# A change to a kernel

A Trainium2 kernel in raw Bass. Each change is traced through the code before it is run; then its result is given, and at the end why.

## The inputs

From the reference program:

~~~python
kernel_name = 'mk_pixart_seq_d2_seqx_r4_36a305'
~~~

The reference program's inputs, by name, type and shape:

~~~text
x: float32 [8, 256, 256]
cond_1024: float32 [8, 256]
ctx_768: float32 [8, 120, 192]
L0_xcond_ln1_w: float32 [256]
L0_xcond_ln1_b: float32 [256]
L0_xcond_g1_w: float32 [256, 256]
L0_xcond_g1_b: float32 [256]
L0_xcond_b1_w: float32 [256, 256]
L0_xcond_b1_b: float32 [256]
L0_xcond_ln2_w: float32 [256]
L0_xcond_ln2_b: float32 [256]
L0_xcond_g2_w: float32 [256, 256]
L0_xcond_g2_b: float32 [256]
L0_xcond_b2_w: float32 [256, 256]
L0_xcond_b2_b: float32 [256]
L0_xcond_sa_wq: float32 [256, 1024]
L0_xcond_sa_wkv: float32 [256, 2048]
L0_xcond_sa_wo: float32 [1024, 256]
L0_xcond_sa_bo: float32 [256]
L0_xcond_ca_lnc_w: float32 [192]
L0_xcond_ca_lnc_b: float32 [192]
L0_xcond_ca_wq: float32 [256, 1024]
L0_xcond_ca_wkv: float32 [192, 2048]
L0_xcond_ca_wo: float32 [1024, 256]
L0_xcond_ca_bo: float32 [256]
L0_xcond_ff_w1: float32 [256, 1024]
L0_xcond_ff_b1: float32 [1024]
L0_xcond_ff_w2: float32 [1024, 256]
L0_xcond_ff_b2: float32 [256]
L1_xcond_W_ada: float32 [256, 1536]
L1_xcond_b_ada: float32 [1536]
L1_xcond_W_qkv: float32 [256, 768]
L1_xcond_b_qkv: float32 [768]
L1_xcond_W_proj: float32 [256, 256]
L1_xcond_b_proj: float32 [256]
L1_xcond_W_ctx: float32 [192, 256]
L1_xcond_b_ctx: float32 [256]
L1_xcond_W_q: float32 [256, 256]
L1_xcond_W_k: float32 [256, 256]
L1_xcond_W_v: float32 [256, 256]
L1_xcond_W_out: float32 [256, 256]
L1_xcond_b_out: float32 [256]
L1_xcond_W_fc1: float32 [256, 1024]
L1_xcond_b_fc1: float32 [1024]
L1_xcond_W_fc2: float32 [1024, 256]
L1_xcond_b_fc2: float32 [256]
~~~

## The kernel

This version passes the check below. Parts that the changes do not touch are left out, as marked.

~~~python
from contextlib import ExitStack
import numpy as np
import concourse.bass as bass
from concourse import mybir
F32 = mybir.dt.float32
F16 = mybir.dt.float16
ALU = mybir.AluOpType
ACT = mybir.ActivationFunctionType
AX_X = mybir.AxisListType.X
P = 128
NB, N, D = 8, 256, 256
KD = D // P
TT = N // P
H = 16
NC, DC = 120, 192
TURNS = NB // 2
HI, LO = 0, 1
PARTS = ((HI, HI), (HI, LO), (LO, HI))
W_SCALE = 64.0
P_SCALE = 1024.0
CHUNK = 1024
COLS = {}
def _columns():
    at = 0
    for name, c in (("ln1_w", 2), ("ln1_b", 2), ("ln2_w", 2), ("ln2_b", 2), ("g1_b", 2), ("b1_b", 2),
                    ("g2_b", 2), ("b2_b", 2), ("lnc_w", 2), ("lnc_b", 2), ("ff_b1", 8), ("b_ada", 12),
                    ("b_qk", 4), ("b_ctx", 2), ("b_fc1", 8)):
        COLS[name] = at
        at += c
    return at
NCOLS = _columns()
class Stage:
    def __init__(self, nc, ctx, index, name, kind, coef, eps, DH=0, cross=False, rope=False, gelu=None, order=0):
        self.index, self.name, self.kind, self.coef, self.eps = index, name, kind, coef, eps
        self.cross, self.rope, self.gelu, self.order = cross, rope, gelu, order
        self.att = kind == "att"
        def sem(what):
            return ctx.enter_context(nc.semaphore(f"{name}_{what}"))
        if self.att:
            self.DH = DH
            self.NK = NC if cross else N
            self.KP = NC if cross else P
            self.KT = self.NK // self.KP
            self.TH = P // DH
            self.M = H * DH // P
            self.HU = 4 if cross else 2
            self.HG = 256 // DH
            self.NG = H // self.HG
            self.UI = self.HG // self.HU
            self.U = self.NG * TT * self.UI
            self.NO = self.NG * TT
            self.ahead = 4 if cross else 6
            self.NQK = self.M
            self.NV = (2 * self.KT) if DH == 64 else 1
            self.s_ready = sem("s_ready")
            self.max_ready = sem("max_ready")
            self.p_ready = sem("p_ready")
            self.pt_ready = sem("pt_ready")
            self.pt_hi = sem("pt_hi")
            self.pt_copied = sem("pt_copied")
            self.av_done = sem("av_done")
            self.rinv_ready = sem("rinv_ready")
            self.o_ready = sem("o_ready")
            self.oT_hi = sem("oT_hi")
            self.oT_done = sem("oT_done")
            self.v_hi = sem("v_hi")
            self.v_ready = sem("v_ready")
            self.vbias = DH == 16 and not cross
            if self.vbias:
                self.v_raw = sem("v_raw")
            self.qk_raw = sem("qk_raw")
            self.qk_out = sem("qk_out")
            if rope:
                self.rope_step = sem("rope_step")
            if cross:
                self.ctx_in = [sem(f"ctx_in{k}") for k in (0, 1)]
                self.chat_ready = sem("chat_ready")
                self.c_f32 = sem("c_f32")
                self.c_hi = sem("c_hi")
                self.cT_ready = sem("cT_ready")
                if rope:
                    self.ctx_stats = sem("ctx_stats")
                    self.ctx_sums = sem("ctx_sums")
                    self.ctx_veps = sem("ctx_veps")
                    self.ctx_rstd = sem("ctx_rstd")
                else:
                    self.c_raw = sem("c_raw")
        else:
            self.g_f32 = sem("g_f32")
            self.g_hi = sem("g_hi")
            self.g_ready = sem("g_ready")
    def stats(self, whose):
        return [(whose, w, 0) for w in ["LN"] + ["CN"] * self.cross]
    def norms(self):
        return [("next", w, 0) for w in ["LX"] + ["CX"] * self.cross]
    def inputs(self):
        return [("next", w, j) for w, j in [("LNT", 0)] + [("CT", 0)] * self.cross
                + [("CP", 0)] * (self.cross and not self.rope)
                + ([("QK", j) for j in range(self.NQK)] if self.att else [])]
    def values(self):
        return [("next", "V", j) for j in range(self.NV)] if self.att else []
    def at_time(self, n):
        return [(what, n - lag) for what, lag in (("S", 0), ("T", 2), ("E", 0), ("AV", 4)) if 0 <= n - lag < self.U]
    def head(self):
        return [("next",) + s for n in range(self.ahead) for s in self.at_time(n)] if self.att else []
    def first_steps(self):
        return ([("next", "W", (self, c)) for c in range(self.chunks)] + self.stats("next") + self.norms()
                + self.inputs() + self.values() + self.stats("later") + self.head())
    def steps(self, nxt, later, heavy=None):
        split = [("own", "W", (heavy, c)) for c in range(heavy.chunks)] if heavy else []
        side = nxt.inputs() if nxt else []
        norms = nxt.norms() if nxt else []
        values = nxt.values() if nxt else []
        stats = later.stats("later") if later else []
        out = []
        if not self.att:
            out = [("own", "F1", 0)] + norms + [("own", "F1", j) for j in range(1, 4)] + side
            if nxt and nxt.att:
                return out + values + nxt.head() + [("own", "WO", 0)] + stats + split
            return out + [("own", "WO", 0)] + stats + split
        follows = nxt.ahead if nxt and nxt.att else 0
        first_side = self.ahead + 1
        last_side = self.U + (1 if nxt and nxt.att and nxt.rope else -1)
        slots = max(1, min(len(side), last_side - first_side))
        first_value = first_side + slots
        value_slots = max(self.U + 3, first_value + 1) - first_value
        end = self.U + max(4, follows)
        due = []
        for n in range(end):
            both = [("own",) + s for s in self.at_time(n)]
            if 0 <= n - self.U < follows:
                both += [("next",) + s for s in nxt.at_time(n - self.U)]
            main = [s for what in ("S", "T", "E") for s in both if s[1] == what]
            products = [s for s in both if s[1] == "AV"]
            if n >= self.ahead:
                out += main
                if n == self.ahead:
                    out += norms
                if n == self.U:
                    out += stats
                if split:
                    out.append(split.pop(0))
                if first_side <= n < first_side + slots:
                    k = n - first_side
                    out += side[k * len(side) // slots:(k + 1) * len(side) // slots]
                if first_value <= n < first_value + value_slots:
                    k = n - first_value
                    out += values[k * len(values) // value_slots:(k + 1) * len(values) // value_slots]
                while due and due[0][0] <= n:
                    out.append(("own", "OT", due.pop(0)[1]))
                out += products
            if 4 <= n < self.U + 4 and (n - 4) % self.UI == self.UI - 1:
                due.append((n + 2, (n - 4) // self.UI))
        out += [("own", "OT", n) for _, n in due]
        return out + [("own", "WO", 0)] + split
JOBS = ("LNT", "CT", "CP", "QK", "V", "OT", "F1", "WO")
def count_jobs(steps):
    return sum(s[1] in JOBS for s in steps)
def build(nc, x_dram, ctx_dram, condT, cols, ropes, rows, weights, out):
    with ExitStack() as ctx:
        def sb(name, shape, dtype=F32):
            return ctx.enter_context(nc.sbuf_tensor(name, shape, dtype))
        def sem(name):
            return ctx.enter_context(nc.semaphore(name))
        stages = [
            Stage(nc, ctx, 0, "sa0", "att", 0, 1e-5, DH=64, rope=True, order=0),
            Stage(nc, ctx, 1, "ca0", "att", 0, 1e-5, DH=64, cross=True, rope=True, order=1),
            Stage(nc, ctx, 2, "ff0", "ffn", 1, 1e-5, gelu=ACT.Gelu),
            Stage(nc, ctx, 3, "sa1", "att", 2, 1e-6, DH=16, order=2),
            Stage(nc, ctx, 4, "ca1", "att", 3, 1e-6, DH=16, cross=True, order=3),
            Stage(nc, ctx, 5, "ff1", "ffn", 4, 1e-6, gelu=ACT.Gelu_apprx_tanh),
        ]
        xs = [x_dram] + [nc.dram_tensor(f"x_after_{st.name}", [NB, N, D], F32, kind="Internal").ap()
                       for st in stages[:-1]] + [out]
        coef_dram = nc.dram_tensor("coefs", [5, NB, P, 4], F32, kind="Internal").ap()
        WSIZE = 8192
        wsplit = [sb(f"wsplit{k}", [P, 2, WSIZE], F16) for k in (0, 1)]
        wload = [sb(f"wload{k}", [P, CHUNK]) for k in (0, 1)]
        chunks = []
        for st in stages:
            pieces = {}
            for src, k, n, at in weights[st.index].values():
                for kt in range(k):
                    col_, rows_ = at + kt * n, min(P, src.shape[0] - kt * P)
                    pieces.setdefault(col_ // CHUNK, []).append(
                        (col_ % CHUNK, rows_, n, src[kt * P:kt * P + rows_, :]))
            chunks.append([pieces[c] for c in sorted(pieces)])
            st.chunks = len(pieces)
        colsb = sb("colsb", [P, NCOLS])
        condsb = sb("condsb", [P, KD, NB])
# ... lines 191 to 211 left out
        cRaw = sb("cRaw", [P, 2, 2, NC], F16)
        stats = sb("stats", [P, TT, 6])
        mv = sb("mv", [P, TT, 2])
        veps = sb("veps", [P, TT])
# ... lines 216 to 236 left out
        def bank(name):
            return ctx.enter_context(nc.psum_tensor(name, [P, 512], F32))
# ... lines 239 to 256 left out
        ln_rstd = sem("ln_rstd")
        xhat_ready = sem("xhat_ready")
        xb_ready = sem("xb_ready")
        h_f32 = sem("h_f32")
# ... lines 261 to 265 left out
        blank0 = sem("blank0")
        y_ready = sem("y_ready")
        pj_ready = sem("pj_ready")
        pj_free = [sem(f"pj_free{k}") for k in (0, 1)]
        mod_w = {name: kbd[name == "W_ada"][:, :, :].rearrange("p h n -> p (h n)") for name, *_ in weights["mod"]}
        def wview(st, name):
            k, n, at = weights[st.index][name][1:4]
            return wsplit[st.index % 2][:, :, at:at + k * n].rearrange("p s (k n) -> p s k n", k=k)
        def vview(t):
            st = t.st
            return vaug[t.par][:, :, 0:st.KT * H * (st.DH + 1)].rearrange("p s (t h d) -> p s t h d", t=st.KT, h=H)
        def kview(t):
            flat = kbd[t.par][:, :, :].rearrange("p h n -> p (h n)")
            return flat[:, 0:H * t.st.NK].rearrange("p (h n) -> p h n", h=H)
        class Batch:
            def __init__(self, st, i, par):
                self.st, self.i, self.par = st, i, par
                self.B = 2 * i + par
                self.G = 2 * i + (par + NB * st.index)
                self.GP = i + TURNS * st.index
        class Jobs:
            def __init__(self, i, per_turn, at):
                self.i, self.per_turn, self.at = i, per_turn, at
            def slot(self):
                j, self.at = self.at, self.at + 1
                return j % 2, self.i * (self.per_turn // 2) + j // 2, self.i * self.per_turn + j + 1
        def chunks_before(st, c):
            return sum(len(x) for x in chunks[:st.index]) + c
        def loads_before(st, c):
            g = chunks_before(st, c)
            flat = [x for stage_chunks in chunks for x in stage_chunks]
            return sum(len(x) for x in flat[g % 2:g:2])
        def walk(eng, run, enter, begin=None):
            enter(stages[0])
            jobs = Jobs(0, 0, 0)
            run(None, Batch(stages[0], 0, 0), Batch(stages[0], 0, 1), jobs, stages[0].first_steps())
            at = jobs.at
            for s, st in enumerate(stages):
                per = count_jobs(st.steps(st, st))
                if begin:
                    begin(st)
                with eng.Fori(0, TURNS - 1) as i:
                    run(Batch(st, i, 0), Batch(st, i, 1), Batch(st, i + 1, 0), Jobs(i, 2 * per, at),
                        st.steps(st, st))
                    run(Batch(st, i, 1), Batch(st, i + 1, 0), Batch(st, i + 1, 1), Jobs(i, 2 * per, at + per),
                        st.steps(st, st))
                at += (NB - 2) * per
                i = TURNS - 1
                nxt = stages[s + 1] if s + 1 < len(stages) else None
                first, second = (Batch(nxt, 0, 0), Batch(nxt, 0, 1)) if nxt else (None, None)
                run(Batch(st, i, 0), Batch(st, i, 1), first, Jobs(0, 0, at), st.steps(st, nxt, nxt))
                at += per
                if nxt:
                    enter(nxt)
                run(Batch(st, i, 1), first, second, Jobs(0, 0, at), st.steps(nxt, nxt))
                at += count_jobs(st.steps(nxt, nxt))
        block = ctx.enter_context(nc.Block())
        @block.sync
        def _(sp):
            sp.dma_start(colsb[:, :], cols).then_inc(param_in, 16)
            sp.dma_start(condsb[:, :, :], condT).then_inc(param_in, 16)
            sp.dma_start(ropesb[:, :, :], ropes).then_inc(param_in, 16)
            sp.dma_start(rowsb[:, :, :], rows.partition_broadcast(P)).then_inc(param_in, 16)
            for name, k, n, at, src in weights["mod"]:
                sp.dma_start(mod_w[name][:, at:at + k * n].rearrange("p (k n) -> p k n", k=k),
                             src.rearrange("(k p) n -> p k n", p=P)).then_inc(mod_w_in, 16)
            def load_x(t, b):
                st = t.st
                if not (st.index == 0 and b is t.par):
                    sp.wait_ge(xhat_ready, t.G - 1)
                    sp.wait_ge(xb_ready, t.G - 1)
                    sp.wait_ge(h_ready, t.G - 1)
                if st.index:
                    sp.wait_ge(stored[t.par], 16 * (t.GP - TURNS + 1) + 1)
                sp.dma_start(xt[t.par][:, :, :], xs[st.index][b].rearrange("(t p) d -> p t d", p=P))\
                    .then_inc(x_in[t.par], 16)
                sp.dma_start(coef[t.par][:, :], coef_dram[st.coef, b]).then_inc(x_in[t.par], 16)
                if st.cross:
                    if b is not t.par:
                        sp.wait_ge(st.chat_ready, t.B - 1)
                    sp.dma_start(ctxt[t.par][0:NC, :], ctx_dram[b]).then_inc(st.ctx_in[t.par], 16)
            def store_y(t, b):
                sp.wait_ge(y_ready, t.G + 1)
                sp.dma_start(xs[t.st.index + 1][b].rearrange("(t p) d -> p t d", p=P), yt[t.par][:, :, :])\
                    .then_inc(stored[t.par], 16)
            for par in (0, 1):
                sp.sem_inc(stored[par], 1)
            sp.wait_ge(coef_ready, 1)
# ... lines 354 to 357 left out
            for s, st in enumerate(stages):
                nxt = stages[s + 1] if s + 1 < len(stages) else None
                with sp.Fori(0, TURNS - 1) as i:
                    for par in (0, 1):
# ... lines 362 to 370 left out
        def _(pool):
# ... lines 372 to 378 left out
            g.memset(epsb[:, 1, :], stages[3].eps)
            g.memset(halfpow[:, :], -0.5).then_inc(ident_step, 1)
            pool.wait_ge(ident_step, 3)
            g.affine_select(out=ident[:, :], in_=ident[:, :], compare_op=ALU.not_equal, fill=1.0, base=0,
                            pattern=[[-1, P]], channel_multiplier=1).then_inc(ident_step, 1)
            g.affine_select(out=headmask[:, :], in_=headmask[:, :], compare_op=ALU.is_ge, fill=0.0, base=0,
                            pattern=[[-16, 8]], channel_multiplier=1).then_inc(ident_step, 1)
            pool.wait_ge(ident_step, 5)
            g.affine_select(out=headmask[:, :], in_=headmask[:, :], compare_op=ALU.is_ge, fill=0.0, base=15,
                            pattern=[[16, 8]], channel_multiplier=-1).then_inc(ident_step, 1)
            pool.wait_ge(ident_step, 6)
            def blank(st, par):
                t = Batch(st, 0, par)
                g.memset(kbd[par][:, :, :], 0.0)
                for kt in range(st.KT):
                    g.memset(vview(t)[:, HI, kt, :, st.DH], 1.0)
                    last = g.memset(vview(t)[:, LO, kt, :, st.DH], 0.0)
                last.then_inc(kv_blank, 1)
                pool.wait_ge(kv_blank, 2 * st.order + par + 1)
            def enter(st):
                if st.att:
                    if st.index:
                        pool.wait_ge(y_ready, NB * st.index - 1)
                    else:
                        pool.wait_ge(mod_mm, 1)
                    blank(st, 0)
                    if st.index == 0:
                        blank(st, 1)
            def norm_rstd(t):
                pool.wait_ge(ln_sums, t.G + 1)
                g.tensor_tensor(veps[:, :], mv[:, :, 1], epsb[:, t.st.index // 3, :], ALU.add)\
                    .then_inc(ln_veps, 1)
                pool.wait_ge(ln_veps, t.G + 1)
                g.tensor_tensor(rstd[:, :], veps[:, :], halfpow[:, :], ALU.pow).then_inc(ln_rstd, 1)
            def add_bias(t):
                pool.wait_ge(x_in[t.par], 32 * (t.GP + 1))
                pool.wait_ge(xhat_ready, t.G + 1)
                g.tensor_tensor(xb[t.par][:, :, :], xt[t.par][:, :, :],
                                rowsb[:, t.st.index, :].unsqueeze(1).to_broadcast([P, TT, D]), ALU.add)\
                    .then_inc(xb_ready, 1)
            def ctx_norm_rstd(t):
                st = t.st
                pool.wait_ge(st.ctx_sums, t.B + 1)
                g.tensor_tensor(cveps[0:NC, :], cmv[0:NC, 1:2], epsb[0:NC, 0, 0:1], ALU.add)\
                    .then_inc(st.ctx_veps, 1)
                pool.wait_ge(st.ctx_veps, t.B + 1)
                g.tensor_tensor(crstd[0:NC, :], cveps[0:NC, :], halfpow[0:NC, 0:1], ALU.pow)\
                    .then_inc(st.ctx_rstd, 1)
            def finish_qk(t, j):
                st, B = t.st, t.B
                kv = kview(t)
                if st.rope:
                    isk = j % 2
                    cols_ = st.NK if isk else N
                    m = 2 * (j // 2)
                    view = lambda buf: buf[:, 0:2 * cols_].rearrange("p (m n) -> p m n", m=2)
                    pool.wait_ge(st.qk_raw, B * st.NQK + j + 1)
                    sin = ropesb[:, 3 if isk else 1, 0:cols_].unsqueeze(1).to_broadcast([P, 2, cols_])
                    g.tensor_tensor(view(sh[j % 2]), view(sh[j % 2]), sin, ALU.mult).then_inc(st.rope_step, 1)
                    pool.wait_ge(st.rope_step, B * st.NQK + j + 1)
                    if not isk:
                        g.tensor_tensor(qT[t.par][:, m:m + 2, :], view(t1[j % 2]), view(sh[j % 2]), ALU.add)\
                            .then_inc(st.qk_out, 1)
                    else:
                        for hh in (0, 1):
                            r = slice(64 * hh, 64 * hh + 64)
                            dst = kv[r, 2 * m + hh:2 * m + 4:2, :]
                            last = g.tensor_tensor(dst, view(t1[j % 2])[r], view(sh[j % 2])[r], ALU.add)
                        last.then_inc(st.qk_out, 1)
                        pool.wait_ge(st.qk_out, B * st.NQK + j + 1)
                elif j == 1:
                    pool.wait_ge(st.qk_raw, B * 2 + 2)
                    for m in (0, 1):
                        last = g.tensor_tensor(
                            kv[:, 8 * m:8 * m + 8, :],
                            ksb[:, m, 0:st.NK].unsqueeze(1).to_broadcast([P, 8, st.NK]),
                            headmask[:, :].unsqueeze(2).to_broadcast([P, 8, st.NK]), ALU.mult)
                    last.then_inc(st.qk_out, 1)
            def run(own, nxt, later, jobs, steps):
                for whose, what, j in steps:
                    t = {"own": own, "next": nxt, "later": later}[whose]
                    if what == "LN":
                        norm_rstd(t)
                    elif what == "CN" and t.st.rope:
                        ctx_norm_rstd(t)
                    elif what == "LX":
                        add_bias(t)
                    elif what == "QK":
                        finish_qk(nxt, j)
            def begin(st):
                if st.att and st.index:
                    pool.wait_ge(y_ready, NB * st.index)
                    blank(st, 1)
            walk(pool, run, enter, begin)
        @block.scalar
        def _(act):
            a = nc.scalar
            def load_chunk(st, c):
                for col_, rows_, n, src in chunks[st.index][c]:
                    act.dma_start(wload[chunks_before(st, c) % 2][0:rows_, col_:col_ + n], src)\
                        .then_inc(w_in[chunks_before(st, c) % 2], 16)
            def begin(st):
                if st.index + 1 < len(stages):
                    nxt = stages[st.index + 1]
                    act.wait_ge(w_ready, chunks_before(nxt, 0))
                    for c in range(2):
                        load_chunk(nxt, c)
            act.wait_ge(blank0, 1)
            for c in range(2):
                load_chunk(stages[0], c)
            act.wait_ge(param_in, 64)
            a.activation(esb[:, :, :], condsb[:, :, :], ACT.Exp, scale=-1.0).then_inc(silu_step, 1)
            a.activation(bq4[:, :], colsb[:, COLS["b_qk"]:COLS["b_qk"] + 2], ACT.Copy, scale=0.25)\
                .then_inc(silu_step, 1)
            act.wait_ge(silu_step, 2)
            def col(name, c, rows_=P):
                return colsb[0:rows_, COLS[name] + c:COLS[name] + c + 1]
            def run(own, nxt, later, jobs, steps):
                    for whose, what, j in steps:
                        t = {"own": own, "next": nxt, "later": later}[whose]
                        st, B = t.st, t.B
                        follows = whose == "next" and own is not None and own.st.att
                        if what in JOBS:
                            k, before, count = jobs.slot()
                            ps = ps_j[k]
                            pv = ps[:, :].rearrange("p (m n) -> p m n", m=2)
                        if what == "W":
                            ws, c = j
                            at = chunks_before(ws, c)
                            if 1 <= c < ws.chunks - 1:
                                act.wait_ge(w_ready, at)
                                load_chunk(ws, c + 1)
                            act.wait_ge(w_in[at % 2], 16 * (loads_before(ws, c) + len(chunks[ws.index][c])))
                            a.activation(wsplit[ws.index % 2][:, HI, c * CHUNK:(c + 1) * CHUNK],
                                         wload[at % 2][:, :], ACT.Copy, scale=W_SCALE).then_inc(w_hi, 1)
                        elif what == "LNT":
                            act.wait_ge(pj_ready, count)
                            act.wait_ge(x_in[t.par], 32 * (t.GP + 1))
                            c = coef[t.par]
                            a.activation(h32[:, 0, :], pv[:, 0, :], ACT.Identity, scale=c[:, 0:1], bias=c[:, 2:3])
                            a.activation(h32[:, 1, :], pv[:, 1, :], ACT.Identity, scale=c[:, 1:2], bias=c[:, 3:4])\
                                .then_inc(h_f32, 1)
                            act.wait_ge(h_f32, t.G + 1)
                            act.sem_inc(pj_free[k], 1)
                            a.activation(hT[:, HI], h32[:, :, :], ACT.Copy).then_inc(h_hi, 1)
                        elif what in ("CT", "CP"):
                            act.wait_ge(pj_ready, count)
                            per = 1 if st.rope else 2
                            nth = B * per + (what == "CP") + 1
                            rows_ = P if what == "CP" else DC - P
                            for m, r in ((0, P), (1, rows_)):
                                src = ps[0:r, m * NC:(m + 1) * NC]
                                if what == "CP":
                                    last = a.activation(c32[0:r, m, :], src, ACT.Identity, scale=1 / W_SCALE,
                                                        bias=col("b_ctx", m))
                                elif st.rope:
                                    last = a.activation(c32[0:r, m, :], src, ACT.Identity,
                                                        scale=col("lnc_w", m, r), bias=col("lnc_b", m, r))
                                else:
                                    last = a.activation(c32[0:r, m, :], src, ACT.Copy)
                            last.then_inc(st.c_f32, 1)
                            act.wait_ge(st.c_f32, nth)
                            act.sem_inc(pj_free[k], 1)
                            dst = cT if what == "CP" or st.rope else cRaw
                            a.activation(dst[:, HI, 0, :], c32[:, 0, :], ACT.Copy)
                            a.activation(dst[0:rows_, HI, 1, :], c32[0:rows_, 1, :], ACT.Copy).then_inc(st.c_hi, 1)
                        elif what == "QK" and not st.rope:
                            act.wait_ge(pj_ready, count)
                            for m in (0, 1):
                                if j == 0:
                                    last = a.activation(qT[t.par][:, m, :], pv[:, m, :], ACT.Identity, scale=0.25 / W_SCALE,
                                                        bias=0.0 if st.cross else bq4[:, m:m + 1])
                                else:
                                    if m == 0 and not (isinstance(B, int) and B == 0):
                                        act.wait_ge(st.qk_out, B)
                                    last = a.activation(ksb[:, m, 0:st.NK], ps[:, m * st.NK:(m + 1) * st.NK],
                                                        ACT.Identity, scale=1 / W_SCALE,
                                                        bias=0.0 if st.cross else col("b_qk", 2 + m))
                            last.then_inc(st.qk_raw, 1)
                            act.wait_ge(st.qk_raw, B * 2 + j + 1)
# ... lines 559 to 572 left out
                        elif what == "E":
# ... lines 574 to 576 left out
                            elif follows:
                                act.wait_ge(own.st.pt_ready, (own.B + 1) * own.st.U + j - 1)
                            for hh in range(st.HU):
                                c = slice(hh * st.NK, (hh + 1) * st.NK)
                                last = a.activation(prob[j % 2][:, c], ps_s[j % 2][:, c], ACT.Exp,
                                                    bias=negmax[j % 2][:, hh:hh + 1])
                            last.then_inc(st.p_ready, 1)
                        elif what == "T":
# ... lines 585 to 587 left out
                            elif follows:
                                act.wait_ge(own.st.av_done, (own.B + 1) * own.st.U + j - 3)
                            a.activation(probT[j % 4][0:st.KP, HI, :], ps_t[j % 2][0:st.KP, :], ACT.Copy,
                                         scale=P_SCALE).then_inc(st.pt_hi, 1)
                        elif what == "OT":
                            act.wait_ge(pj_ready, count)
                            g_, tt = j // TT, j % TT
                            a.activation(oT[:, HI, 2 * g_:2 * g_ + 2, tt * P:tt * P + P],
                                         ps[:, 0:256].rearrange("p (f n) -> p f n", f=2), ACT.Copy)\
                                .then_inc(st.oT_hi, 1)
                        elif what == "F1":
                            act.wait_ge(pj_ready, count)
                            if j >= 2:
                                act.wait_ge(st.g_ready, B * 4 + j - 1)
                            name = "ff_b1" if st.index == 2 else "b_fc1"
                            for m in (0, 1):
                                last = a.activation(t1[j % 2][:, m * N:(m + 1) * N], pv[:, m, :], st.gelu,
                                                    scale=1 / W_SCALE, bias=col(name, 2 * j + m))
                            last.then_inc(st.g_f32, 1)
                            act.wait_ge(st.g_f32, B * 4 + j + 1)
                            act.sem_inc(pj_free[k], 1)
                            a.activation(oT[:, HI, 2 * j:2 * j + 2, :],
                                         t1[j % 2][:, :].rearrange("p (m n) -> p m n", m=2), ACT.Copy)\
                                .then_inc(st.g_hi, 1)
            walk(act, run, lambda st: None, begin)
        @block.vector
        def _(dve):
            v = nc.vector
            dve.wait_ge(silu_step, 2)
            v.tensor_scalar(esb[:, :, :], esb[:, :, :], 1.0, None, ALU.add).then_inc(mod_step, 1)
            dve.wait_ge(mod_step, 1)
            v.reciprocal(esb[:, :, :], esb[:, :, :]).then_inc(mod_step, 1)
# ... lines 620 to 629 left out
            for s in range(5):
                for k in range(KD):
                    if s < 2:
                        w = colsb[:, COLS[("ln1_w", "ln2_w")[s]] + k:COLS[("ln1_w", "ln2_w")[s]] + k + 1]
                        b_ = colsb[:, COLS[("ln1_b", "ln2_b")[s]] + k:COLS[("ln1_b", "ln2_b")[s]] + k + 1]
                        gain, shift = modsb[:, 4 * s + k, :], modsb[:, 4 * s + 2 + k, :]
                        v.tensor_scalar(coefsb[:, s, :, k], gain, w, None, ALU.mult)
                        last = v.scalar_tensor_tensor(coefsb[:, s, :, 2 + k], gain, b_, shift, ALU.mult, ALU.add)
                    else:
# ... lines 639 to 644 left out
            def norm(t):
                xs_ = xt[t.par]
                dve.wait_ge(x_in[t.par], 32 * (t.GP + 1))
                for tt in range(TT):
                    last = v.bn_stats(stats[:, tt, :], xs_[:, tt, :])
                last.then_inc(ln_stats, 1)
                dve.wait_ge(ln_stats, t.G + 1)
                v.memset(tick[:, :], 0.0)
                for tt in range(TT):
                    last = v.bn_aggr(mv[:, tt, :], stats[:, tt, :])
                last.then_inc(ln_sums, 1)
            def normalise(t):
                xs_ = xt[t.par]
                dve.wait_ge(ln_rstd, t.G + 1)
                if not (isinstance(t.G, int) and t.G == 0):
                    dve.wait_ge(h_ready, t.G)
                for tt in range(TT):
                    last = v.tensor_scalar(xhat[:, tt, :], xs_[:, tt, :], mv[:, tt, 0:1],
                                           rstd[:, tt:tt + 1], ALU.subtract, ALU.mult)
                last.then_inc(xhat_ready, 1)
            def norm_ctx(t):
                st = t.st
                rows_ = ctxt[t.par][0:NC, :]
                dve.wait_ge(st.ctx_in[t.par], 16 * (t.i + 1))
                if st.rope:
                    v.bn_stats(cstats[0:NC, :], rows_).then_inc(st.ctx_stats, 1)
                    dve.wait_ge(st.ctx_stats, t.B + 1)
                    v.memset(tick[:, :], 0.0)
                    v.bn_aggr(cmv[0:NC, :], cstats[0:NC, :]).then_inc(st.ctx_sums, 1)
            def normalise_ctx(t):
                st = t.st
                rows_ = ctxt[t.par][0:NC, :]
                if st.rope:
                    dve.wait_ge(st.ctx_rstd, t.B + 1)
                    v.tensor_scalar(chat[0:NC, :], rows_, cmv[0:NC, 0:1], crstd[0:NC, 0:1],
                                    ALU.subtract, ALU.mult).then_inc(st.chat_ready, 1)
                else:
                    v.tensor_copy(chat[0:NC, :], rows_).then_inc(st.chat_ready, 1)
            def run(own, nxt, later, jobs, steps):
                    for whose, what, j in steps:
                        t = {"own": own, "next": nxt, "later": later}[whose]
                        st, B = t.st, t.B
                        follows = whose == "next" and own is not None and own.st.att
                        if what in JOBS:
                            k, before, count = jobs.slot()
                            ps = ps_j[k]
                        if what == "W":
# ... lines 692 to 695 left out
                            v.scalar_tensor_tensor(dst[:, LO], wload[at % 2][:, :], W_SCALE, dst[:, HI],
                                                   ALU.mult, ALU.subtract).then_inc(w_ready, 1)
                        elif what == "LNT":
                            dve.wait_ge(h_hi, t.G + 1)
                            v.tensor_tensor(hT[:, LO], h32[:, :, :], hT[:, HI], ALU.subtract)\
                                .then_inc(h_ready, 1)
                        elif what in ("CT", "CP"):
                            per = 1 if st.rope else 2
                            dve.wait_ge(st.c_hi, B * per + (what == "CP") + 1)
                            dst, done = (cT, st.cT_ready) if what == "CP" or st.rope else (cRaw, st.c_raw)
                            rows_ = P if what == "CP" else DC - P
# ... lines 707 to 730 left out
                        elif what == "QK" and st.rope:
# ... lines 732 to 734 left out
                            if j >= 2 or not (isinstance(B, int) and B == 0):
                                dve.wait_ge(st.qk_out, B * st.NQK + j - 1)
                            cos = ropesb[:, 2 if isk else 0, 0:n].unsqueeze(1).to_broadcast([P, 2, n])
                            v.tensor_tensor(t1[j % 2][:, 0:2 * n].rearrange("p (m n) -> p m n", m=2),
                                            ps[:, 0:2 * n].rearrange("p (m n) -> p m n", m=2), cos, ALU.mult)
                            v.stream_shuffle(sh[j % 2][:, 0:2 * n], ps[:, 0:2 * n], [c ^ 1 for c in range(32)])\
                                .then_inc(st.qk_raw, 1)
                            dve.wait_ge(st.qk_raw, B * st.NQK + j + 1)
                            dve.sem_inc(pj_free[k], 1)
                        elif what == "V":
# ... lines 745 to 765 left out
                        elif what == "S":
# ... lines 767 to 769 left out
                            elif follows:
                                dve.wait_ge(own.st.p_ready, (own.B + 1) * own.st.U + j - 1)
                            v.tensor_reduce(negmax[j % 2][:, 0:st.HU],
                                            ps_s[j % 2][:, 0:st.HU * st.NK].rearrange("p (h n) -> p h n", h=st.HU),
# ... lines 774 to 792 left out
                        elif what == "WO":
# ... lines 794 to 797 left out
                            v.scalar_tensor_tensor(yt[t.par][:, :, :], ps[:, :].rearrange("p (t d) -> p t d", t=TT),
                                                   1 / W_SCALE, xb[t.par][:, :, :], ALU.mult, ALU.add)\
                                .then_inc(y_ready, 1)
                            dve.wait_ge(y_ready, t.G + 1)
                            dve.sem_inc(pj_free[k], 1)
            walk(dve, run, lambda st: None)
        @block.tensor
        def _(pe):
# ... lines 806 to 823 left out
            def enter(st):
                if st.index:
                    pe.wait_ge(w_ready, chunks_before(st, st.chunks))
            def project(ps_out, lhsT, rhs, rows_):
                todo = [(k, r, a_, b_) for k, r in enumerate(rows_) for a_, b_ in PARTS]
                for n, (k, r, a_, b_) in enumerate(todo):
                    last = te.matmul(ps_out, lhsT(a_, k, r), rhs(b_, k, r), start=(n == 0),
                                     stop=(n == len(todo) - 1))
                return last
            def run(own, nxt, later, jobs, steps):
                    for whose, what, j in steps:
                        t = {"own": own, "next": nxt, "later": later}[whose]
# ... lines 836 to 842 left out
                        if what == "LNT" and st.index == 0 and own is None:
                            pe.wait_ge(w_ready, chunks_before(st, st.chunks))
                        if what == "LNT":
                            pe.wait_ge(xhat_ready, t.G + 1)
                            for f in range(KD):
                                for tt in range(TT):
# ... lines 849 to 890 left out
                        elif what == "S":
                            if j % (TT * st.UI) == 0:
                                if st.rope:
                                    pe.wait_ge(st.qk_out, B * st.NQK + 2 * (j // (TT * st.UI)) + 2)
                                else:
                                    pe.wait_ge(st.qk_raw, (B + 1) * 2)
# ... lines 897 to 899 left out
                            elif follows:
                                pe.wait_ge(own.st.p_ready, (own.B + 1) * own.st.U + j - 1)
                            grp, rest = j // (TT * st.UI), j % (TT * st.UI)
                            tt, h0 = rest // st.UI, grp * st.HG + (rest % st.UI) * st.HU
# ... lines 904 to 911 left out
                        elif what == "T":
# ... lines 913 to 915 left out
                            elif follows:
                                pe.wait_ge(own.st.pt_copied, (own.B + 1) * own.st.U + j - 1)
                            for blk in range(4):
                                last = te.transpose(ps_t[j % 2][0:st.KP, blk * P:(blk + 1) * P],
                                                    prob[j % 2][:, blk * st.KP:(blk + 1) * st.KP], ident[:, :])
                            last.then_inc(st.pt_ready, 1)
                        elif what == "AV":
# ... lines 923 to 929 left out
                            if j % st.UI == 0:
                                if n >= 2:
                                    pe.wait_ge(st.o_ready, B * st.NO + n - 1)
                                elif follows:
                                    pe.wait_ge(own.st.o_ready, (own.B + 1) * own.st.NO + n - 1)
                            grp, rest = j // (TT * st.UI), j % (TT * st.UI)
                            w = st.DH + 1
# ... lines 937 to 976 left out
def kernel(**inputs):
# ... lines 978 to 982 left out
    def dram(name, a):
        a = np.ascontiguousarray(a)
        arrays[name] = a
        return nc.dram_tensor(name, a.shape, _mybir.dt.from_np(a.dtype), kind="ExternalInput").ap()
    L0, L1 = "L0_xcond_", "L1_xcond_"
    g = {k: np.asarray(v) for k, v in inputs.items()}
    def columns(v):
        v = np.concatenate([v, np.zeros((-len(v)) % P, v.dtype)])
        return v.reshape(-1, P).T
# ... lines 992 to 1007 left out
    def w(name):
        return dram("in_" + name, g[name])
    def place(*items):
        out, at = {}, 0
        for name, src, n in items:
            k = -(-src.shape[0] // P)
            out[name] = (src, k, n, at)
            at += k * n
        return out
# ... lines 1017 to 1029 left out
    mod, at = [], 0
# ... lines 1031 to 1037 left out
    out = nc.dram_tensor("out_0", [NB, N, D], _mybir.dt.float32, kind="ExternalOutput").ap()
# ... lines 1039 to 1042 left out
~~~

## The check

Each version is built for the chip and then run in the instruction-level simulator with its race detector on. The run must end, and the outputs must be finite and agree with the reference within bounds. A version can fail by a data race, a semaphore race, a deadlock, NaN or inf, wrong values, a read of memory that it has not written, or a refusal by the build. The simulator fills memory that was never written with NaN and refuses most reads of bytes that still belong to an earlier tile.

## Change 1, to the kernel above

~~~diff
--- before.py
+++ after.py
@@ -91,12 +91,15 @@
             self.g_ready = sem("g_ready")
     def stats(self, whose):
         return [(whose, w, 0) for w in ["LN"] + ["CN"] * self.cross]
-    def norms(self):
-        return [("next", w, 0) for w in ["LX"] + ["CX"] * self.cross]
-    def inputs(self):
-        return [("next", w, j) for w, j in [("LNT", 0)] + [("CT", 0)] * self.cross
-                + [("CP", 0)] * (self.cross and not self.rope)
-                + ([("QK", j) for j in range(self.NQK)] if self.att else [])]
+    def norms(self, whose):
+        return [(whose, w, 0) for w in ["LX"] + ["CX"] * self.cross]
+    def turned(self, whose):
+        return [(whose, w, 0) for w in ["LNT"] + ["CT"] * self.cross]
+    def queries_keys(self):
+        qk = [("next", "QK", j) for j in range(self.NQK)] if self.att else []
+        if self.cross and not self.rope:
+            qk.insert(1, ("next", "CP", 0))
+        return qk
     def values(self):
         return [("next", "V", j) for j in range(self.NV)] if self.att else []
     def at_time(self, n):
@@ -104,26 +107,30 @@
     def head(self):
         return [("next",) + s for n in range(self.ahead) for s in self.at_time(n)] if self.att else []
     def first_steps(self):
-        return ([("next", "W", (self, c)) for c in range(self.chunks)] + self.stats("next") + self.norms()
-                + self.inputs() + self.values() + self.stats("later") + self.head())
+        return ([("next", "W", (self, c)) for c in range(self.chunks)] + self.stats("next")
+                + self.norms("next") + [("next", "XB", 0)] + self.turned("next") + self.queries_keys()
+                + self.values() + self.stats("later") + self.head())
     def steps(self, nxt, later, heavy=None):
         split = [("own", "W", (heavy, c)) for c in range(heavy.chunks)] if heavy else []
-        side = nxt.inputs() if nxt else []
-        norms = nxt.norms() if nxt else []
+        norms = nxt.norms("next") if nxt and not (nxt is self and self.cross) else []
+        side = (nxt.turned("next") if norms else []) + nxt.queries_keys() if nxt else []
+        early = later is not None and later is nxt and later.cross
+        bias = [("next", "XB", 0)] if nxt else []
         values = nxt.values() if nxt else []
         stats = later.stats("later") if later else []
         out = []
         if not self.att:
-            out = [("own", "F1", 0)] + norms + [("own", "F1", j) for j in range(1, 4)] + side
+            out = [("own", "F1", 0)] + norms + bias + [("own", "F1", j) for j in range(1, 4)] + side
             if nxt and nxt.att:
                 return out + values + nxt.head() + [("own", "WO", 0)] + stats + split
             return out + [("own", "WO", 0)] + stats + split
         follows = nxt.ahead if nxt and nxt.att else 0
-        first_side = self.ahead + 1
+        first_side = self.ahead + (1 if norms else 0)
         last_side = self.U + (1 if nxt and nxt.att and nxt.rope else -1)
         slots = max(1, min(len(side), last_side - first_side))
         first_value = first_side + slots
         value_slots = max(self.U + 3, first_value + 1) - first_value
+        assert first_value + value_slots <= self.U + 4
         end = self.U + max(4, follows)
         due = []
         for n in range(end):
@@ -135,9 +142,11 @@
             if n >= self.ahead:
                 out += main
                 if n == self.ahead:
-                    out += norms
+                    out += norms + bias
                 if n == self.U:
                     out += stats
+                if n == end - 2 and early:
+                    out += later.norms("later")
                 if split:
                     out.append(split.pop(0))
                 if first_side <= n < first_side + slots:
@@ -149,6 +158,8 @@
                 while due and due[0][0] <= n:
                     out.append(("own", "OT", due.pop(0)[1]))
                 out += products
+                if n == end - 1 and early:
+                    out += later.turned("later")
             if 4 <= n < self.U + 4 and (n - 4) % self.UI == self.UI - 1:
                 due.append((n + 2, (n - 4) // self.UI))
         out += [("own", "OT", n) for _, n in due]
@@ -314,7 +325,7 @@
                 nxt = stages[s + 1] if s + 1 < len(stages) else None
                 first, second = (Batch(nxt, 0, 0), Batch(nxt, 0, 1)) if nxt else (None, None)
                 run(Batch(st, i, 0), Batch(st, i, 1), first, Jobs(0, 0, at), st.steps(st, nxt, nxt))
-                at += per
+                at += count_jobs(st.steps(st, nxt, nxt))
                 if nxt:
                     enter(nxt)
                 run(Batch(st, i, 1), first, second, Jobs(0, 0, at), st.steps(nxt, nxt))
@@ -412,7 +423,10 @@
                 g.tensor_tensor(rstd[:, :], veps[:, :], halfpow[:, :], ALU.pow).then_inc(ln_rstd, 1)
             def add_bias(t):
                 pool.wait_ge(x_in[t.par], 32 * (t.GP + 1))
-                pool.wait_ge(xhat_ready, t.G + 1)
+                if t.st.cross:
+                    pool.wait_ge(y_ready, t.G - 1)
+                else:
+                    pool.wait_ge(xhat_ready, t.G + 1)
                 g.tensor_tensor(xb[t.par][:, :, :], xt[t.par][:, :, :],
                                 rowsb[:, t.st.index, :].unsqueeze(1).to_broadcast([P, TT, D]), ALU.add)\
                     .then_inc(xb_ready, 1)
@@ -461,7 +475,7 @@
                         norm_rstd(t)
                     elif what == "CN" and t.st.rope:
                         ctx_norm_rstd(t)
-                    elif what == "LX":
+                    elif what == "XB":
                         add_bias(t)
                     elif what == "QK":
                         finish_qk(nxt, j)
~~~

### Trace

1. The hunks, in order.
 - Schedule helpers: `norms(whose)` and `turned(whose)` (LNT, CT) take an owner. `queries_keys()` holds QK, with CP inserted at index 1 for a cross stage without rope. `inputs()` goes.
 - `first_steps`: adds an `XB` step and keeps the norms, turned, QK, V order.
 - `steps`: a cross stage following itself drops the norms and turned steps of `nxt`. `early` adds `later.norms` at `end - 2` and `later.turned` at `end - 1`. `first_side` moves by one and an assert is added. Touches xhat, chat, h32, hT, c32, cT, cRaw and the `ps_j` banks.
 - `walk`: `at` now grows by the real job count of the last-but-one run.
 - `add_bias`: a cross stage waits `y_ready >= G-1` instead of `xhat_ready >= G+1`. Touches xb and xt.
 - Pool `run`: the bias add is keyed on `XB`, no longer on `LX`.

2. Is every batch normalised exactly once? For sa0 to ca0, `sa0.steps(sa0, ca0, ca0)` has `later` different from `nxt`, so `early` is false. `sa0.steps(ca0, ca0)` has norms for ca0 batch 0 as `next` and `early` true, so batch 1 follows as `later`. In the ca0 loop, own 0 / nxt 1 / later 2: norms of 1 are dropped and 2 is done early. The last loop trip has own 5, nxt 6, later 7 and does 7. `ca0.steps(ca0, ff0, ff0)` (own 6, nxt 7) drops the norms of 7, already done, and `early` is false because ff0 is not ca0. `ca0.steps(ff0, ff0)` does ff0 batch 0 as `next`. sa1 to ca1 is the same. Each batch appears once.

3. Do the job counts agree? The ca0 `per` is 8 QK, 2 V, 8 OT, 1 WO, 1 LNT, 1 CT = 21. It is odd, but a turn has 42 jobs, so `per_turn // 2` is 21 per bank and the parity repeats. Own 6 has two jobs fewer (no LNT, no CT), 19, and `at += count_jobs(st.steps(st, nxt, nxt))` adds 19. Adding `per` would have been wrong by two; the hunk covers that. For non-cross stages the count equals `per`. Pool, ACT, DVE and the PE call `walk` with the same lists.

4. Slots. For ca0, U = 8, ahead = 4, end = 12. `first_side` = 4 and `last_side` = 9, so there are 5 slots with 8 QK: QK0 at n=4, QK1-2 at 5, QK3 at 6, QK4-5 at 7, QK6-7 at 8. V goes to 9 and 10. The head of the next batch has S0 at n=8 needing `qk_out` for QK0 and QK1, and S2 at n=10 needing QK3. Both come earlier. For ca1, `first_side` = 4, `last_side` = 7, three slots hold QK0, CP, QK1, and V comes at n=10. The assert holds: `first_value + value_slots` is 11, at most 12.

5. Is hT or cT overwritten while still needed? `turned("later")` is emitted at n = 11, after V at 10 and all QK. On ACT, LNT first waits `pj_ready, count`, set by the PE after its LNT job. The Trainium skill's TensorE page says matmuls start and complete in program order, so the earlier QK and V reads of hT and cT are over. DVE writes the LO halves after `h_hi` and `c_hi`, later still. From sa0 to ca0, end is 16+4 = 20 and V is placed by n = 19, still ahead of the turned steps in that iteration. This closes.

6. Is h32 or c32 rewritten too soon? DVE reads h32 of batch G before `h_ready`. QK must consume that hT, and LNT of G+1 comes after those jobs on the PE. For ca1 the order is CT(0), QK0, CP(0), QK1, V, CT(1), then QK0, CP(1), QK1, V, CT(2). The counts `nth` = 2B+1 for CT and 2B+2 for CP give 1, 2, 3, 4, 5: they still alternate. cRaw is rewritten by CT(B+1) after the PE has run CP(B), and cT by CP(B+1) after V(B). The exact PE waits of QK and V are left out.

7. xhat and chat are single buffers. `normalise` for G waits `dve.wait_ge(h_ready, t.G)`, so LNT of G-1 is finished and the PE has read xhat. For chat, DVE has passed `dve.wait_ge(st.c_hi, ...)` for CT(B) before it reaches CX(B+1) in its own order. That wait implies the PE has read chat.

8. mv, rstd, cmv and crstd: LN(later) is at n = U = 8 and LX(later) at n = 10 in the same run. `ln_rstd >= G+1` is set by Pool at its LN step, which needs only `ln_sums`. The next LN overwrites mv a run later, and Pool rewrites rstd only after that LN's `ln_sums`, issued after `normalise` on DVE. The LN before LX order is kept at the boundary too: ca0 batch 0 LX at n=6, batch 1 LN at 16, LX at 18.

9. The new bias wait: what does xb[par] need? Its previous reader is WO of G-2 and its write needs `y_ready >= G-1`, which is exactly the new wait. ca0 batch 0 has G = 8 and waits for 7, which is sa0 batch 6; batch 1 waits for 8. Stage 0 is not cross, so no negative case arises. The removed xhat wait did not order the xt read, which has `x_in` with `32 * (GP + 1)`. For non-cross stages LX is still in the run of own G-1, after WO of G-2, so the xhat wait still orders xb there.

10. Can a reload hit xt, coef or ctxt? `load_x` waits for `xhat_ready`, `xb_ready` and `h_ready` at G-1, covering DVE, Pool and the ACT coef read of batch G-2. ctxt waits `chat_ready` at B-1. Earlier normalising makes `xhat_ready` rise sooner, yet `xb_ready` still holds xt until Pool has read it.

11. Is there a cycle? LN(G) in own G-2's run needs load G, which needs XB(G-2), done in own G-3's run. Pool's `begin(ca0)` waits `y_ready` 8, while DVE's remaining steps for sa0 batch 7 need Pool only up to LN and CN of batch 1, already issued. The PE's LNT(later) at n = end-1 waits for xhat written at end-2, ahead of it on DVE. PE LNT and CT read no stage weights, so `enter` order does not matter to them. No cycle appears.

12. CP now follows QK0 in ca1. QK0 is the query, from hT; only QK1 needs cT. If the PE waited for `cT_ready` at j = 0 it would hang, but those PE lines are left out (partly left out: run). The printed code separates j == 0 (query) from j == 1 (keys), and nothing printed asks for cT at j = 0. Whether DVE's omitted `LX` branch uses `t` is also unseen; Pool's `XB` branch and ACT's `LNT` and `CT` branches use `t`.

13. `pj_free` is raised by ACT and by DVE, but each bank has one job outstanding if the PE waits for `pj_free` before each job (those lines are left out); the shared list assigns banks in turn, and step 3 keeps the counts equal. `XB` matches no branch printed on ACT, DVE or PE.

14. Weighing: no printed line leads to a fault. The riskiest access is ACT's early rewrite of hT and cT for `later`, closed by `act.wait_ge(pj_ready, count)` behind the PE's V and QK jobs. The remaining doubt is the omitted PE wait for QK0 of ca1. The forecast is that the version passes.

Verdict before the run: it passes the check (chance of passing: 84 in 100).

### Result

The version passed the check.

## Why change 1 passed

A near version deadlocked:

~~~text
DeadlockException: Deadlock detected!
simulate(): machine quiescent with 10 timeline(s) still parked — deadlock:
  Core 0: ACT waits for PE, PE waits for ACT.
  The program has branches, so an instruction said to be still to come may never run.
  Core 0: ACT is stuck at I-2843 (EventSemaphore, just before kernel.py:532): pj_ready (Sem214) is 335 and must be >= 338. PE I-12319 (Matmult, kernel.py:863) would add 1, but comes 4 instructions after I-12315, where PE is stuck; 120 more instructions would add to it.
[cut]
~~~

From that version to this one:

~~~diff
--- before.py
+++ after.py
@@ -326,5 +326,5 @@
                 first, second = (Batch(nxt, 0, 0), Batch(nxt, 0, 1)) if nxt else (None, None)
                 run(Batch(st, i, 0), Batch(st, i, 1), first, Jobs(0, 0, at), st.steps(st, nxt, nxt))
-                at += per
+                at += count_jobs(st.steps(st, nxt, nxt))
                 if nxt:
                     enter(nxt)
~~~

The easiest place to break is the job numbering. In the ca0 loop a run has 21 jobs: 8 QK, 2 V, 8 OT, 1 WO, and the LNT and CT of `later`. The run of own 6 has `later` = ff0, so `early` is false and the run has 19. `at += count_jobs(st.steps(st, nxt, nxt))` carries 19 forward.

The near version adds `per`, 21. Recount of jobs issued: first steps 13, seven sa0 runs of 22 make 167, the last sa0 run 23 makes 190, six ca0 runs make 316, own 6 makes 335. That is the message's `pj_ready` value. With `per`, `at` is 337, so the first job of the next run, ff0's LNT, expects 338, as the message says. The true count is 336. Bank parity does not change, since the error is two.

PE waits in turn for ACT, likely on `pj_free` with a `before` one too high; those PE lines are left out. The deciding rule, from the code, is that `i * per_turn` plus `Jobs.at` must equal the jobs issued so far.

The original kernel could add `per`, because there a run's job count did not depend on `later`. In the cross stages the xb reuse is kept by `pool.wait_ge(y_ready, t.G - 1)`; no run shows its removal.

On a chip. No chip run of this version is shown, and a pass in the simulator leaves that open.

The trace in hindsight. Step 3 decided it: it recounts 21 against 19 and says "Adding `per` would have been wrong by two", which the near run confirms with 335 present where 338 was awaited and 336 was true. Steps 5, 12 and 13 rest partly on left-out PE and DVE lines: the PE's reads before V and QK, the wait at QK0 of ca1, and the `LX` branch. The pass settles for the simulator that QK0 ahead of CP does not hang and that `LX` is handled on DVE. It also settles there the early reuse of hT, cT, xhat and chat.

To carry over. When a schedule change makes a run's job list depend on what follows it, recount every boundary run and check that each running offset used in semaphore targets adds that run's own count, not the loop's.
